# A change to a kernel

A Trainium2 kernel in Tile. Each change is traced through the code before it is run; then its result is given, and at the end why.

## The inputs

From the reference program:

~~~python
kernel_name = 'mk_adj_resnorm_d2_adj_1024_38a92d'
def setup_inputs(seed: int = 0):
    np.random.seed(seed)
    _w = jnp.asarray
    def _rec_inputs():
        import jax
        import jax.numpy as jnp
        _gk = jax.random.key(seed)
        x = -0.0003929 + 0.9999 * jax.random.normal(jax.random.fold_in(_gk, 1), (32, 512, 1024), jnp.float32)
        _w = (1.0 + jnp.arange(512, dtype=jnp.float32)) ** -0.5
        _w = _w / _w.mean()
        _pij = jnp.clip(0.0625 * _w[:, None] * _w[None, :], 0.0, 1.0)
        _a = jax.random.uniform(jax.random.fold_in(_gk, 2), (512, 512)) < _pij
        _a = jnp.logical_or(_a, jnp.swapaxes(_a, -1, -2))
        _a = jnp.logical_or(_a, jnp.eye(512, dtype=bool))
        _af = _a.astype(jnp.float32)
        _af = _af * jax.random.uniform(jax.random.fold_in(_gk, 3), (512, 512), jnp.float32, 0.05, 0.198159)
        adj = _af
        return x, adj
    x, adj = _rec_inputs()
    def _L0_gnn_setup():
        import jax, jax.numpy as jnp
        import numpy as np
        NEG_SLOPE = 0.01
        key = jax.random.key(seed)
        k1, k2, k3, k4, k5 = jax.random.split(key, 5)
        B, C, N, O = (32, 512, 1024, 512)
        x = jax.random.normal(k1, (B, C, N), dtype=jnp.float32)
        wq = jax.random.normal(k2, (C,), dtype=jnp.float32) * (1.0 / np.sqrt(C))
        wk = jax.random.normal(k3, (C,), dtype=jnp.float32) * (1.0 / np.sqrt(C))
        wm = jax.random.normal(k4, (O, C), dtype=jnp.float32) * (1.0 / np.sqrt(C))
        bm = jax.random.normal(k5, (O,), dtype=jnp.float32) * 0.01
        return {'x': x, 'wq': wq, 'wk': wk, 'wm': wm, 'bm': bm}
    _L0_gnn_all = _L0_gnn_setup()
    _L0_gnn_in = {k: v for k, v in _L0_gnn_all.items() if k in ('wq', 'wk', 'bm', )}
    del _L0_gnn_all
    def _L1_gnn_setup():
        import jax, jax.numpy as jnp
        import numpy as np
        DIM = 199
        K_HOP = 3
        def _khop_support(n, k):
            A = np.eye(n, dtype=np.float64)
            idx = np.arange(n)
            A[idx, (idx + 1) % n] = 1.0
            A[(idx + 1) % n, idx] = 1.0
            S = np.linalg.matrix_power(A, k)
            return (S > 0).astype(np.float32)
        key = jax.random.key(seed)
        kx, kk = jax.random.split(key)
        batch, n, f = (256, DIM, 1024)
        x = jax.random.normal(kx, (batch, n, f), dtype=jnp.float32)
        support = jnp.asarray(_khop_support(n, K_HOP))
        limit = float(np.sqrt(6.0 / (n + n)))
        kernel = jax.random.uniform(kk, (n, n), minval=-limit, maxval=limit, dtype=jnp.float32)
        bias = jnp.zeros((f,), dtype=jnp.float32)
        return {'x': x, 'support': support, 'kernel': kernel, 'bias': bias}
    _L1_gnn_all = _L1_gnn_setup()
    _L1_gnn_in = {k: v for k, v in _L1_gnn_all.items() if k in ('bias', )}
    del _L1_gnn_all
    return {
        "x": x,
        "adj": adj,
        "L0_gnn_wq": _L0_gnn_in["wq"],
        "L0_gnn_wk": _L0_gnn_in["wk"],
        "L0_gnn_bm": _L0_gnn_in["bm"],
        "L1_gnn_bias": _L1_gnn_in["bias"],
    }
~~~

## The kernel

This version passes the check below.

~~~python
from contextlib import ExitStack
import concourse.bass as bass
import concourse.tile as tile
from concourse import mybir
from concourse.masks import make_identity
from concourse._compat import with_exitstack
F32 = mybir.dt.float32
BF16 = mybir.dt.bfloat16
I8 = mybir.dt.int8
U32 = mybir.dt.uint32
AF = mybir.ActivationFunctionType
ALU = mybir.AluOpType
AX = mybir.AxisListType
NEG_SLOPE = 0.01
EPS = 1e-5
TINY = 2.0**-126
FAR = -1e30
@with_exitstack
def gat_gcn_resnorm_kernel(
    ctx: ExitStack,
    tc: tile.TileContext,
    x: bass.AP,
    adj: bass.AP,
    wq: bass.AP,
    wk: bass.AP,
    bm: bass.AP,
    bias: bass.AP,
    out: bass.AP,
):
    nc = tc.nc
    P = 128
    B, C, N = x.shape
    CT = C // P
    NT = N // P
    H = 512
    NH = N // H
    CE = C // 2 + 1
    ZW = C + 2
    G = P // 2
    RH = 60
    R = 2 * RH
    NB = N // R + 1
    LAST = N - (NB - 1) * R
    TL = 48
    NS = 2 * ((NB - 1) * RH + TL)
    const = ctx.enter_context(tc.tile_pool(name="const", bufs=1))
    xpool = ctx.enter_context(tc.tile_pool(name="xpool", bufs=12))
    tpool = ctx.enter_context(tc.tile_pool(name="tpool", bufs=2))
    gpool = ctx.enter_context(tc.tile_pool(name="gpool", bufs=1))
    ypool = ctx.enter_context(tc.tile_pool(name="ypool", bufs=4))
    vpool = ctx.enter_context(tc.tile_pool(name="vpool", bufs=4))
    junk = ctx.enter_context(tc.tile_pool(name="junk", bufs=1))
    small = ctx.enter_context(tc.tile_pool(name="small", bufs=3))
    ps_mm = ctx.enter_context(tc.tile_pool(name="ps_mm", bufs=3, space=bass.MemoryType.PSUM))
    ps_t = ctx.enter_context(tc.tile_pool(name="ps_t", bufs=1, space=bass.MemoryType.PSUM))
    dram = ctx.enter_context(tc.tile_pool(name="dram", bufs=1, space=bass.MemoryType.DRAM))
    ident = const.tile([P, P], F32, name="ident")
    make_identity(nc, ident)
    mhalf = const.tile([P, 1], F32, name="mhalf")
    nc.vector.memset(mhalf, -0.5)
    adj_sb = const.tile([P, CT, C], F32, name="adj_sb")
    nc.sync.dma_start(out=adj_sb, in_=adj.rearrange("(r p) c -> p r c", p=P))
    wq_sb = const.tile([P, CT], F32, name="wq_sb")
    nc.scalar.dma_start(out=wq_sb, in_=wq.rearrange("(t p) -> p t", p=P))
    wk_sb = const.tile([P, CT], F32, name="wk_sb")
    nc.scalar.dma_start(out=wk_sb, in_=wk.rearrange("(t p) -> p t", p=P))
    bm_sb = const.tile([P, CT], F32, name="bm_sb")
    nc.scalar.dma_start(out=bm_sb, in_=bm.rearrange("(t p) -> p t", p=P))
    bias_bc = const.tile([P, N], F32, name="bias_bc")
    nc.scalar.dma_start(out=bias_bc, in_=bias.partition_broadcast(P))
    tri = const.tile([P, 2, G], F32, name="tri")
    nc.vector.memset(tri, 1.0)
    for half in range(2):
        p0 = half * G
        nc.gpsimd.affine_select(
            out=tri[p0 : p0 + G, 0, :], in_=tri[p0 : p0 + G, 0, :], pattern=[[-2, G]],
            compare_op=ALU.is_ge, fill=0.0, base=half * RH, channel_multiplier=1,
        )
        nc.gpsimd.affine_select(
            out=tri[p0 : p0 + G, 1, :], in_=tri[p0 : p0 + G, 1, :], pattern=[[2, G]],
            compare_op=ALU.is_ge, fill=0.0, base=-2 - half * RH, channel_multiplier=-1,
        )
    nc.vector.memset(tri[:, :, 0:1], 1.0)
    for row, i in ((0, 0), (G, 1)):
        nc.vector.memset(tri[row : row + 1, i, :], 1.0)
        nc.vector.memset(tri[row : row + 1, 1 - i, :], 0.0)
    el = const.tile([P, 2], F32, name="el")
    nc.vector.memset(el[:, 0:1], 1.0)
    nc.vector.memset(el[:, 1:2], NEG_SLOPE)
    nc.vector.memset(el[0:1, :], 0.0)
    nc.vector.memset(el[G : G + 1, :], 0.0)
    nel = const.tile([P, 2], F32, name="nel")
    nc.vector.tensor_scalar(nel, el, -1.0, None, ALU.mult)
    first = const.tile([P, 2 * N - P], BF16, name="first")
    nc.vector.memset(first, TINY)
    nc.gpsimd.affine_select(
        out=first, in_=first, pattern=[[-1, 2 * N - P]], compare_op=ALU.is_ge,
        fill=0.0, base=N - P - 1, channel_multiplier=1,
    )
    zrow = const.tile([P, NT, ZW], F32, name="zrow")
    zs = const.tile([P, NB, ZW], F32, name="zs")
    nc.vector.memset(zs, 0.0)
    nc.vector.memset(zs[:, :, 0:1], FAR)
    nc.vector.memset(zs[:, :, C + 1 : ZW], 1.0)
    for row in (0, G):
        nc.vector.memset(zs[row : row + 1, :, C + 1 : ZW], 0.0)
    xs = {}
    def load(b, ct):
        xt = xpool.tile([P, N], F32, name=f"x_{b}_{ct}", tag="x")
        nc.sync.dma_start(out=xt, in_=x[b, ct * P : (ct + 1) * P, :])
        xs.setdefault(b, []).append(xt)
    for b in range(3):
        for ct in range(CT):
            load(b, ct)
    tdb = [dram.tile([3 * NS, ZW], F32, name=f"td{i}", tag=f"td{i}") for i in range(2)]
    for td in tdb:
        nc.sync.dma_start(
            out=td.rearrange("(s u) c -> s u c", u=3)[N:NS, 0, :], in_=zs[P + N - NS : P, 0, :]
        )
        odd = td.rearrange("(s w u) c -> s w (u c)", w=2, u=3)
        for r in range(0, NS // 2, P):
            n = min(P, NS // 2 - r)
            nc.sync.dma_start(
                out=odd[r : r + n, 1, ZW : 3 * ZW],
                in_=zs[0:n, 0:2, :].rearrange("p j c -> p (j c)"),
            )
    wmT = const.tile([P, CT, ZW], F32, name="wmT")
    for ct in range(CT):
        pt = ps_mm.tile([P, C], F32, name=f"pt_{ct}", tag="mm")
        for ot in range(CT):
            nc.tensor.transpose(
                pt[:, ot * P : (ot + 1) * P], adj_sb[:, ot, ct * P : (ct + 1) * P], ident
            )
        if ct % 2:
            nc.scalar.copy(wmT[:, ct, 1 : C + 1], pt)
        else:
            nc.vector.tensor_copy(wmT[:, ct, 1 : C + 1], pt)
    nc.vector.tensor_copy(wmT[:, :, 0], wq_sb)
    nc.vector.tensor_copy(wmT[:, :, C + 1], wk_sb)
    w1 = adj_sb
    nc.vector.tensor_tensor(w1, adj_sb, adj_sb, ALU.mult)
    for ct in range(CT):
        nc.vector.tensor_tensor(
            w1[:, ct, ct * P : (ct + 1) * P], w1[:, ct, ct * P : (ct + 1) * P], ident, ALU.add
        )
    info = {}
    ys = {}
    vs = {}
    ranks = {}
    due = {}
    gs = {}
    us = {}
    ops = {}
    zps = {}
    tabs = {}
    tds = {}
    mixes = {}
    bws = {}
    def project(b, nt, part):
        xb = xs[b]
        if part == 0:
            zps[b, nt] = ps_mm.tile([P, 2, H], F32, name=f"zp_{b}_{nt}", tag="mm")
        zp = zps[b, nt]
        for ct in range(part * CT // 2, (part + 1) * CT // 2):
            for h in range(2):
                nc.tensor.matmul(
                    zp[:, h, 0:CE],
                    xb[ct][:, nt * P : (nt + 1) * P],
                    wmT[:, ct, h * CE : (h + 1) * CE],
                    start=(ct == 0),
                    stop=(ct == CT - 1),
                )
        if part == 1:
            nc.scalar.copy(
                zrow[:, nt, :].rearrange("p (h c) -> p h c", h=2), zps.pop((b, nt))[:, :, 0:CE]
            )
    def spread(b):
        qb = ps_mm.tile([P, N], F32, name=f"qb_{b}", tag="mm")
        for nt in range(NT):
            nc.tensor.transpose(
                qb[:, nt * P : (nt + 1) * P], zrow[:, nt, 0:1].to_broadcast([P, P]), ident
            )
        qs = junk.tile([P, N], F32, name=f"qs_{b}", tag="qs")
        nc.scalar.copy(qs, qb)
        kc = small.tile([P, NT], F32, name=f"kc_{b}", tag="kc")
        nc.vector.tensor_copy(kc, zrow[:, :, C + 1])
        nc.vector.memset(zrow[:, :, C + 1], 1.0)
        td = tdb[b % 2]
        rank = small.tile([P, NT], F32, name=f"rank_{b}", tag="rank")
        ranki = small.tile([P, NT], U32, name=f"ranki_{b}", tag="ranki")
        sgn = small.tile([P, NT], F32, name=f"sgn_{b}", tag="sgn")
        qmax = small.tile([P, 1], F32, name=f"qmax_{b}", tag="qmax")
        bw = small.tile([P, 2], F32, name=f"bw_{b}", tag="bw")
        ranks[b] = (rank, ranki)
        tds[b] = td
        bws[b] = bw
        info[b] = (qs, kc, sgn, qmax)
    def place(b, nt):
        rank, ranki = ranks[b]
        qs = info[b][0]
        o = N - P - nt * P
        lt = junk.tile([P, N], I8, name=f"lt_{b}_{nt}", tag="lt")
        nc.vector.scalar_tensor_tensor(
            lt, qs, zrow[:, nt, 0:1], first[:, o : o + N],
            ALU.subtract, ALU.is_lt, accum_out=rank[:, nt : nt + 1],
        )
        nc.vector.tensor_scalar(ranki[:, nt : nt + 1], rank[:, nt : nt + 1], 3.0, None, ALU.mult)
    def send(b, nt):
        td, ranki = tds[b], ranks[b][1]
        sc = nc.gpsimd.indirect_dma_start(
            out=td[:, :],
            out_offset=bass.IndirectOffsetOnAxis(ap=ranki[:, nt : nt + 1], axis=0),
            in_=zrow[:, nt, :],
            in_offset=None,
            bounds_check=3 * N - 3,
            oob_is_err=False,
        )
        tc.declare_no_dep(sc.ins, group=f"sc_{b}", reason="ranks are distinct")
        tc.add_to_no_dep_group(f"sc_{b}", sc.ins)
    def order(b, nt):
        place(b, nt)
        send(b, nt)
    def top(b):
        qs, kc, sgn, qmax = info[b]
        nc.vector.tensor_reduce(qmax, qs, AX.X, ALU.max)
        nc.vector.tensor_scalar(bws[b], nel, qmax, None, ALU.mult)
    def count(b, nt):
        qs, kc, sgn, qmax = info[b]
        sg = junk.tile([P, N], I8, name=f"sg_{b}_{nt}", tag="sg")
        nc.scalar.activation(
            sg, qs, AF.Sign, bias=kc[:, nt : nt + 1], accum_out=sgn[:, nt : nt + 1]
        )
    def share(b):
        qs, kc, sgn, qmax = info[b]
        half = small.tile([P, NT], U32, name=f"half_{b}", tag="half")
        nc.vector.tensor_scalar(half, sgn, -0.25, 0.25 * N - 0.25, ALU.mult, ALU.add)
        idx = small.tile([P, NT], U32, name=f"idx_{b}", tag="idx")
        nc.vector.tensor_scalar(idx, half, 2.0, None, ALU.mult)
        t = small.tile([P, 2, NT], F32, name=f"tk_{b}", tag="tk")
        nc.vector.tensor_scalar(t[:, 0, :], kc, qmax, 0.0, ALU.add, ALU.min)
        nc.vector.tensor_scalar(t[:, 1, :], kc, qmax, 0.0, ALU.add, ALU.max)
        tl = small.tile([P, NT], F32, name=f"tl_{b}", tag="tl")
        nc.vector.scalar_tensor_tensor(tl, t[:, 0, :], NEG_SLOPE, t[:, 1, :], ALU.mult, ALU.add)
        ac = small.tile([P, NT, 3], F32, name=f"ac_{b}", tag="ac")
        nc.scalar.activation(ac[:, :, 1], t[:, 0, :], AF.Exp, scale=1.0 - NEG_SLOPE)
        nc.scalar.activation(ac[:, :, 2], t[:, 1, :], AF.Exp, scale=NEG_SLOPE - 1.0)
        info[b] = (idx, ac, kc, tl)
    def fetch(b):
        zd = tds[b].rearrange("(s u) c -> s u c", u=3)
        full = zd[0 : (NB - 1) * R, 0, :].rearrange("(j q p) c -> q p j c", q=2, p=RH)
        for half in range(2):
            r = (NB - 1) * R + half * RH
            n = min(RH, N - r)
            nc.sync.dma_start(
                out=zs[half * G + 1 : half * G + 1 + n, NB - 1, :], in_=zd[r : r + n, 0, :]
            )
        for j0, j1 in ((0, 2), (NB - 2, NB - 1), (2, NB - 2)):
            for half in range(2):
                nc.sync.dma_start(
                    out=zs[half * G + 1 : half * G + 1 + RH, j0:j1, :],
                    in_=full[half, :, j0:j1, :],
                )
    def weigh(b, part):
        bw = bws[b]
        if part == 0:
            w = small.tile([P, 2, NB], F32, name=f"w_{b}", tag="w")
            lt = junk.tile([P, 2, NB, G], F32, name=f"lw_{b}", tag="lw")
            tabs[b] = (lt, w)
        lt, w = tabs[b]
        some = ((NB - 2, NB), (0, 2)) if part == 0 else ((0, NB - 2), (2, NB))
        for i, (j0, j1) in enumerate(some):
            nc.scalar.activation(
                w[:, i, j0:j1], zs[:, j0:j1, 0], AF.Exp,
                bias=bw[:, i : i + 1], scale=el[:, i : i + 1],
            )
        for i, (j0, j1) in enumerate(some):
            nc.vector.tensor_tensor(
                lt[:, i, j0:j1],
                tri[:, i, :].unsqueeze(1).to_broadcast([P, j1 - j0, G]),
                w[:, i, j0:j1].unsqueeze(2).to_broadcast([P, j1 - j0, G]),
                ALU.mult,
            )
    def table(b, step):
        lt, td = tabs[b][0], tds[b].rearrange("(s w u) c -> s w u c", w=2, u=3)
        tp = ps_t.tile([P, 2, H], F32, name=f"tp_{b}_{step}", tag="t")
        js = (NB - 1 - step, step)
        for h in range(2):
            for i, j in enumerate(js):
                nc.tensor.matmul(
                    tp[i * G : (i + 1) * G, h, 0:CE], lt[:, i, j, :],
                    zs[:, j, h * CE : (h + 1) * CE], start=True, stop=True,
                )
        ts = tpool.tile([P, ZW], F32, name=f"ts_{b}_{step}", tag="ts")
        nc.scalar.copy(ts.rearrange("p (h c) -> p h c", h=2), tp[:, :, 0:CE])
        for i, j in enumerate(js):
            to = j - 1 + 2 * i
            if 0 <= to < NB and i == 0:
                nc.gpsimd.tensor_copy(zs[0:1, to, 1:ZW], ts[0:1, 1:ZW])
            elif 0 <= to < NB:
                nc.scalar.copy(zs[G : G + 1, to, 1:ZW], ts[G : G + 1, 1:ZW])
        for i, j in enumerate(js):
            n = RH if j < NB - 1 else TL
            nc.sync.dma_start(
                out=td[j * RH : j * RH + n, 0, 1 + i, :], in_=ts[i * G + 1 : i * G + 1 + n, :]
            )
    def pick(b, mt):
        idx = info[b][0]
        if mt == 0:
            gs[b] = gpool.tile([P, NT, 3 * ZW], F32, name=f"g_{b}", tag="g")
        nc.gpsimd.indirect_dma_start(
            out=gs[b][:, mt, :],
            out_offset=None,
            in_=tds[b].rearrange("(s u) c -> s (u c)", u=3),
            in_offset=bass.IndirectOffsetOnAxis(ap=idx[:, mt : mt + 1], axis=0),
            bounds_check=N,
            oob_is_err=False,
        )
    def shares(b, k0=0, k1=NT):
        idx, ac, kc, tl = info[b]
        if k0 == 0:
            g = gs.pop(b).rearrange("p k (u c) -> p k u c", u=3)
            ra = small.tile([P, NT, 3], F32, name=f"ra_{b}", tag="ra")
            mixes[b] = (g, ra)
        g, ra = mixes[b]
        n, ks = k1 - k0, slice(k0, k1)
        t = small.tile([P, NT], F32, name=f"s_{b}_{k0}", tag="s")[:, 0:n]
        den = small.tile([P, NT], F32, name=f"den_{b}_{k0}", tag="den")[:, 0:n]
        nc.vector.tensor_tensor(t, g[:, ks, 0, 0], kc[:, ks], ALU.add)
        nc.vector.scalar_tensor_tensor(t, t, NEG_SLOPE, t, ALU.mult, ALU.max)
        nc.vector.tensor_tensor(t, t, tl[:, ks], ALU.subtract)
        nc.scalar.activation(ac[:, ks, 0], t, AF.Exp)
        nc.vector.tensor_tensor(ra[:, ks], g[:, ks, :, C + 1], ac[:, ks], ALU.mult)
        nc.vector.tensor_reduce(den, ra[:, ks], AX.X, ALU.add)
        nc.vector.reciprocal(den, den)
        nc.vector.tensor_tensor(
            ra[:, ks], ac[:, ks], den.unsqueeze(2).to_broadcast([P, n, 3]), ALU.mult
        )
    def scale(b, some):
        g, ra = mixes[b]
        for k in some:
            u = g[:, k, 1, 1 : C + 1]
            nc.scalar.activation(u, u, AF.Copy, scale=ra[:, k, 1:2])
    def gain(b, some):
        g, ra = mixes[b]
        for k in some:
            u = g[:, k, 1, 1 : C + 1]
            for i in (2, 0):
                nc.vector.scalar_tensor_tensor(
                    u, g[:, k, i, 1 : C + 1], ra[:, k, i : i + 1], u, ALU.mult, ALU.add
                )
            us.setdefault(b, []).append(u)
    def stats(key, t):
        who = "_".join(str(i) for i in key)
        st = small.tile([P, NH, 6], F32, name=f"st_{who}", tag="st")
        for h in range(NH):
            nc.vector.bn_stats(st[:, h, :], t[:, h * H : (h + 1) * H])
        mv = small.tile([P, 2], F32, name=f"mv_{who}", tag="mv")
        nc.vector.bn_aggr(mv, st)
        due[key] = [t, mv]
    def root(*key):
        mv = due[key][1]
        rs = small.tile([P, 1], F32, name="rs_" + "_".join(str(i) for i in key), tag="rs")
        nc.gpsimd.tensor_scalar(rs, mv[:, 1:2], EPS, None, ALU.add)
        nc.gpsimd.tensor_tensor(rs, rs, mhalf, ALU.pow)
        due[key].append(rs)
    def shift(*key):
        t, mv, rs = due[key]
        nb = small.tile([P, 1], F32, name="nb_" + "_".join(str(i) for i in key), tag="nb")
        nc.vector.scalar_tensor_tensor(nb, mv[:, 0:1], -1.0, rs, ALU.mult, ALU.mult)
        due[key].append(nb)
    def apply(*key):
        t, mv, rs, nb = due.pop(key)
        nc.scalar.activation(t, t, AF.Identity, bias=nb, scale=rs)
    def turn(b, ot):
        ub = us[b]
        op = ps_mm.tile([P, N], F32, name=f"op_{b}_{ot}", tag="mm")
        for mt in range(NT):
            nc.tensor.transpose(
                op[:, mt * P : (mt + 1) * P], ub[mt][:, ot * P : (ot + 1) * P], ident
            )
        t = ypool.tile([P, N], F32, name=f"y_{b}_{ot}", tag="y")
        nc.scalar.activation(t, op, AF.Relu, bias=bm_sb[:, ot : ot + 1])
        ys.setdefault(b, []).append(t)
    def join(b, ot):
        if ot > 0:
            shift(0, b, ot - 1)
        t = ys[b][ot]
        nc.vector.tensor_tensor(t, t, xs[b][ot], ALU.add)
        stats((0, b, ot), t)
        if ot > 0:
            apply(0, b, ot - 1)
    def layer1(b, mt, h):
        yt = ys[b]
        if h == 0:
            ops[b, mt] = ps_mm.tile([P, N], F32, name=f"o1_{b}_{mt}", tag="mm")
        op = ops[b, mt]
        for ct in range(CT):
            nc.tensor.matmul(
                op[:, h * H : (h + 1) * H],
                w1[:, ct, mt * P : (mt + 1) * P],
                yt[ct][:, h * H : (h + 1) * H],
                start=(ct == 0),
                stop=(ct == CT - 1),
            )
    def layer1g(b, mts, ct):
        yt = ys[b]
        for mt in mts:
            if ct == 0:
                ops[b, mt] = ps_mm.tile([P, N], F32, name=f"o1_{b}_{mt}", tag="mm")
            for h in range(NH):
                nc.tensor.matmul(
                    ops[b, mt][:, h * H : (h + 1) * H],
                    w1[:, ct, mt * P : (mt + 1) * P],
                    yt[ct][:, h * H : (h + 1) * H],
                    start=(ct == 0),
                    stop=(ct == CT - 1),
                )
    def stats1(b, mt):
        t = vpool.tile([P, N], F32, name=f"v_{b}_{mt}", tag="v")
        nc.vector.tensor_tensor(t, ops.pop((b, mt)), bias_bc, ALU.add)
        stats((1, b, mt), t)
        vs[b, mt] = t
    def store(b, mt):
        nc.sync.dma_start(out=out[b, mt * P : (mt + 1) * P, :], in_=vs.pop((b, mt)))
    def last(b, mt):
        op = ops.pop((b, mt))
        t = vpool.tile([P, N], F32, name=f"v_{b}_{mt}", tag="v")
        st = small.tile([P, NH, 6], F32, name=f"st_1_{b}_{mt}", tag="st")
        mv = small.tile([P, 2], F32, name=f"mv_1_{b}_{mt}", tag="mv")
        halves = [slice(h * H, (h + 1) * H) for h in range(NH)]
        for h, some in enumerate(halves):
            nc.vector.tensor_tensor(t[:, some], op[:, some], bias_bc[:, some], ALU.add)
            nc.vector.bn_stats(st[:, h, :], t[:, some])
            if h == 0:
                shift(1, b, mt - 1)
                apply(1, b, mt - 1)
                store(b, mt - 1)
        nc.vector.bn_aggr(mv, st)
        due[1, b, mt] = [t, mv]
        root(1, b, mt)
        shift(1, b, mt)
        t, mv, rs, nb = due.pop((1, b, mt))
        nc.scalar.activation(t[:, halves[0]], t[:, halves[0]], AF.Identity, bias=nb, scale=rs)
        nc.vector.tensor_scalar(
            t[:, halves[1]], t[:, halves[1]], rs, nb, ALU.mult, ALU.add
        )
        for some in halves:
            nc.sync.dma_start(out=out[b, mt * P : (mt + 1) * P, some], in_=t[:, some])
    def begin():
        for z in range(NT):
            project(0, z, 0)
            project(0, z, 1)
        spread(0)
        for nt in range(NT):
            order(0, nt)
        top(0)
        fetch(0)
        for z in range(NT):
            project(1, z, 0)
            project(1, z, 1)
            count(0, z)
        share(0)
        weigh(0, 0)
        weigh(0, 1)
        spread(1)
        for z in range(NT):
            project(2, z, 0)
            if 2 * z < NB:
                table(0, 2 * z)
            if z < NT // 2:
                order(1, 2 * z)
            project(2, z, 1)
            if 2 * z + 1 < NB:
                table(0, 2 * z + 1)
            if z < NT // 2:
                order(1, 2 * z + 1)
            if z == NT // 2:
                for mt in range(NT):
                    pick(0, mt)
                top(1)
                fetch(1)
            if z >= NT // 2:
                for nt in range(3 * z - 12, min(3 * z - 9, NT)):
                    count(1, nt)
        spread(2)
        share(1)
    def opening():
        place(2, 0)
        weigh(1, 0)
        place(2, 1)
        place(2, 2)
        table(1, 0)
        table(1, 1)
        weigh(1, 1)
        shares(0, 0, NT // 2)
        for k in range(NT // 2):
            scale(0, [k])
            gain(0, [k])
            if k % 2:
                table(1, 2 + k // 2)
        shares(0, NT // 2, NT)
        for k in range(NT // 2, NT):
            scale(0, [k])
            gain(0, [k])
            if k % 2:
                table(1, 2 + k // 2)
        for nt in range(3):
            send(2, nt)
        for ot in range(CT):
            turn(0, ot)
            if ot < NB - 6:
                table(1, 6 + ot)
            join(0, ot)
            root(0, 0, ot)
            load(3, ot)
        shift(0, 0, CT - 1)
        apply(0, 0, CT - 1)
        for mt in range(NT):
            pick(1, mt)
        for nt in range(3, NT):
            place(2, nt)
            send(2, nt)
        for nt in range(NT):
            count(2, nt)
        top(2)
        fetch(2)
        for ct in range(CT):
            layer1g(0, range(CT - 1), ct)
        for mt in range(CT - 1):
            stats1(0, mt)
            root(1, 0, mt)
        for ct in range(CT):
            layer1g(0, (CT - 1,), ct)
        shift(1, 0, 0)
        apply(1, 0, 0)
    def slot(s):
        new, mid, old = s + 2, s + 1, s - 1
        tz = NT // 2
        for z in range(NT):
            step = 2 * (z - tz)
            project(new, z, 0)
            if z == 0:
                stats1(old, CT - 1)
                shares(s)
                shift(1, old, 1)
                shift(1, old, 2)
                scale(s, range(NT // 2))
            if step >= 0:
                table(mid, step)
            if z == 6:
                root(0, s, 1)
                turn(s, 2)
            project(new, z, 1)
            if z == 0:
                root(1, old, CT - 1)
                apply(1, old, 1)
                gain(s, range(2))
                store(old, 0)
                store(old, 1)
            if z == 1:
                gain(s, range(2, NT // 2))
                scale(s, range(NT // 2, NT))
                apply(1, old, 2)
                store(old, 2)
            if z == 2:
                shift(1, old, CT - 1)
                weigh(mid, 0)
                weigh(mid, 1)
                gain(s, range(NT // 2, 6))
                apply(1, old, CT - 1)
                store(old, CT - 1)
            if z == 3:
                gain(s, range(6, NT))
                share(mid)
            if z == 5:
                root(0, s, 0)
            if z in (4, 5):
                turn(s, z - 4)
            if z == 6:
                turn(s, 3)
            if step >= 0:
                table(mid, step + 1)
            if z in (4, 5):
                join(s, z - 4)
            if z == 6:
                join(s, 2)
                root(0, s, 2)
                join(s, 3)
                root(0, s, 3)
            if z == 7:
                shift(0, s, CT - 1)
                apply(0, s, CT - 1)
            if new + 1 < B and z in (5, 6):
                load(new + 1, z - 5)
        table(mid, NB - 1)
        spread(new)
        if new + 1 < B:
            for ct in (2, 3):
                load(new + 1, ct)
        for h in range(CT * NH):
            layer1(s, h // NH, h % NH)
            if h < 3:
                for nt in range(3 * h, min(3 * h + 3, NT)):
                    order(new, nt)
                    count(new, nt)
            if h == 2:
                stats1(s, 0)
                root(1, s, 0)
                top(new)
            if h == 3:
                for mt in range(NT):
                    pick(mid, mt)
                fetch(new)
            if h == 4:
                stats1(s, 1)
                root(1, s, 1)
                shift(1, s, 0)
                apply(1, s, 0)
            if h == 6:
                stats1(s, 2)
                root(1, s, 2)
            if h == 6 and new == B - 1:
                weigh(new, 0)
                weigh(new, 1)
                table(new, 0)
    def end():
        s, mid, old = B - 2, B - 1, B - 3
        table(mid, 1)
        stats1(old, CT - 1)
        root(1, old, CT - 1)
        shares(s, 0, NT // 2)
        for k in range(NT // 2):
            scale(s, [k])
            gain(s, [k])
            if k % 2:
                table(mid, 2 + k // 2)
        shares(s, NT // 2, NT)
        for k in range(NT // 2, NT):
            scale(s, [k])
            gain(s, [k])
            if k % 2:
                table(mid, 2 + k // 2)
        for mt in range(1, CT):
            shift(1, old, mt)
            apply(1, old, mt)
        for mt in range(CT):
            store(old, mt)
        share(mid)
        for ot in range(CT):
            turn(s, ot)
            if ot < NB - 6:
                table(mid, 6 + ot)
            join(s, ot)
            root(0, s, ot)
        shift(0, s, CT - 1)
        apply(0, s, CT - 1)
        for mt in range(NT):
            pick(mid, mt)
        for ct in range(CT):
            layer1g(s, range(CT - 1), ct)
        for mt in range(CT - 1):
            stats1(s, mt)
            root(1, s, mt)
        for ct in range(CT):
            layer1g(s, (CT - 1,), ct)
        for mt in range(CT - 1):
            shift(1, s, mt)
        for k0, k1 in ((0, 4), (4, 6), (6, NT)):
            shares(mid, k0, k1)
            scale(mid, range(k0, k1))
            gain(mid, range(k0, k1))
            if k0 == 4:
                stats1(s, CT - 1)
                root(1, s, CT - 1)
                apply(1, s, 0)
                apply(1, s, 1)
        for ot in range(CT):
            turn(mid, ot)
            join(mid, ot)
            root(0, mid, ot)
        shift(0, mid, CT - 1)
        apply(0, mid, CT - 1)
        shift(1, s, CT - 1)
        apply(1, s, 2)
        apply(1, s, CT - 1)
        for mt in range(CT):
            store(s, mt)
        for ct in range(CT):
            layer1g(mid, range(CT - 1), ct)
        for ct in range(CT):
            layer1g(mid, (CT - 1,), ct)
        for mt in range(CT - 1):
            stats1(mid, mt)
            root(1, mid, mt)
            if mt > 0:
                shift(1, mid, mt - 1)
                apply(1, mid, mt - 1)
                store(mid, mt - 1)
        last(mid, CT - 1)
    with tc.manual_schedule():
        begin()
        opening()
        for s in range(1, B - 2):
            slot(s)
        end()
_INS = ["x", "adj", "L0_gnn_wq", "L0_gnn_wk", "L0_gnn_bm", "L1_gnn_bias"]
_OUTS = [((32, 512, 1024), "float32")]
def kernel(**inputs):
    import numpy as _np
    import concourse.bacc as _bacc
    import concourse.tile as _tile
    from concourse import mybir as _mybir
    from concourse.bass_utils import run_bass_kernel_spmd as _run
    nc = _bacc.Bacc("TRN2", target_bir_lowering=False, num_devices=1)
    arrays, args = {}, []
    for name in _INS:
        a = _np.ascontiguousarray(inputs[name])
        arrays[f"in_{name}_dram"] = a
        args.append(nc.dram_tensor(f"in_{name}_dram", a.shape, _mybir.dt.from_np(a.dtype), kind="ExternalInput").ap())
    for i, (shape, dtype) in enumerate(_OUTS):
        dt = _mybir.dt.from_np(_np.dtype(dtype))
        args.append(nc.dram_tensor(f"out_{i}_dram", shape, dt, kind="ExternalOutput").ap())
    with _tile.TileContext(nc) as tc:
        gat_gcn_resnorm_kernel(tc, *args)
    r = _run(nc, [arrays], core_ids=[0])
    got = tuple(r.results[0][f"out_{i}_dram"] for i in range(len(_OUTS)))
    return got[0]
~~~

## The check

Each version is built for the chip and then run in the instruction-level simulator with its race detector on. The run must end, and the outputs must be finite and agree with the reference within bounds. A version can fail by a data race, a semaphore race, a deadlock, NaN or inf, wrong values, a read of memory that it has not written, or a refusal by the build. The simulator fills memory that was never written with NaN and refuses most reads of bytes that still belong to an earlier tile. Tile gives a tile its slot at its first write; tiles of one tag take their slots in the order in which the code first writes them, while other ready work may be reordered; a deadlock over slots is found when the kernel is built.

## Change 1, to the kernel above

~~~diff
--- before.py
+++ after.py
@@ -389,32 +389,22 @@
         stats((0, b, ot), t)
         if ot > 0:
             apply(0, b, ot - 1)
-    def layer1(b, mt, h):
+    def layer1(b, mt, h, cts=range(CT)):
         yt = ys[b]
-        if h == 0:
+        if (b, mt) not in ops:
             ops[b, mt] = ps_mm.tile([P, N], F32, name=f"o1_{b}_{mt}", tag="mm")
-        op = ops[b, mt]
-        for ct in range(CT):
+        for ct in cts:
             nc.tensor.matmul(
-                op[:, h * H : (h + 1) * H],
+                ops[b, mt][:, h * H : (h + 1) * H],
                 w1[:, ct, mt * P : (mt + 1) * P],
                 yt[ct][:, h * H : (h + 1) * H],
                 start=(ct == 0),
                 stop=(ct == CT - 1),
             )
     def layer1g(b, mts, ct):
-        yt = ys[b]
         for mt in mts:
-            if ct == 0:
-                ops[b, mt] = ps_mm.tile([P, N], F32, name=f"o1_{b}_{mt}", tag="mm")
             for h in range(NH):
-                nc.tensor.matmul(
-                    ops[b, mt][:, h * H : (h + 1) * H],
-                    w1[:, ct, mt * P : (mt + 1) * P],
-                    yt[ct][:, h * H : (h + 1) * H],
-                    start=(ct == 0),
-                    stop=(ct == CT - 1),
-                )
+                layer1(b, mt, h, (ct,))
     def stats1(b, mt):
         t = vpool.tile([P, N], F32, name=f"v_{b}_{mt}", tag="v")
         nc.vector.tensor_tensor(t, ops.pop((b, mt)), bias_bc, ALU.add)
@@ -531,133 +521,125 @@
             root(1, 0, mt)
         for ct in range(CT):
             layer1g(0, (CT - 1,), ct)
-        shift(1, 0, 0)
-        apply(1, 0, 0)
+        shares(1, 0, NT // 2)
+        scale(1, range(NT // 2))
+        gain(1, range(NT // 2))
     def slot(s):
         new, mid, old = s + 2, s + 1, s - 1
-        tz = NT // 2
+        tz, oz = NT // 2, NT // 2 - 1
         for z in range(NT):
-            step = 2 * (z - tz)
+            step, ot = 2 * (z - tz), z - oz
             project(new, z, 0)
             if z == 0:
+                for mt in range(CT - 1):
+                    shift(1, old, mt)
                 stats1(old, CT - 1)
-                shares(s)
-                shift(1, old, 1)
-                shift(1, old, 2)
-                scale(s, range(NT // 2))
             if step >= 0:
                 table(mid, step)
-            if z == 6:
-                root(0, s, 1)
-                turn(s, 2)
+            if ot == 0:
+                turn(s, ot)
+            if 0 < ot <= CT:
+                root(0, s, ot - 1)
             project(new, z, 1)
             if z == 0:
                 root(1, old, CT - 1)
+                shares(s, NT // 2, NT)
+                apply(1, old, 0)
+            if z == 1:
+                scale(s, (4, 5))
+                gain(s, (4, 5))
+                shift(1, old, CT - 1)
                 apply(1, old, 1)
-                gain(s, range(2))
-                store(old, 0)
-                store(old, 1)
-            if z == 1:
-                gain(s, range(2, NT // 2))
-                scale(s, range(NT // 2, NT))
-                apply(1, old, 2)
-                store(old, 2)
             if z == 2:
-                shift(1, old, CT - 1)
                 weigh(mid, 0)
                 weigh(mid, 1)
-                gain(s, range(NT // 2, 6))
-                apply(1, old, CT - 1)
-                store(old, CT - 1)
-            if z == 3:
-                gain(s, range(6, NT))
-                share(mid)
-            if z == 5:
-                root(0, s, 0)
-            if z in (4, 5):
-                turn(s, z - 4)
-            if z == 6:
-                turn(s, 3)
+                scale(s, (6, 7))
+                gain(s, (6, 7))
+                apply(1, old, 2)
+            if 0 < ot < CT:
+                turn(s, ot)
             if step >= 0:
                 table(mid, step + 1)
-            if z in (4, 5):
-                join(s, z - 4)
-            if z == 6:
-                join(s, 2)
-                root(0, s, 2)
-                join(s, 3)
-                root(0, s, 3)
-            if z == 7:
+            if 0 <= ot < CT:
+                join(s, ot)
+            if z == 3:
+                share(mid)
+                apply(1, old, CT - 1)
+            if ot == CT:
                 shift(0, s, CT - 1)
                 apply(0, s, CT - 1)
-            if new + 1 < B and z in (5, 6):
-                load(new + 1, z - 5)
+            if z < CT:
+                store(old, z)
+            if new + 1 < B and 0 < ot <= CT:
+                load(new + 1, ot - 1)
+        spread(new)
+        layer1(s, 0, 0, range(0, CT // 2))
         table(mid, NB - 1)
-        spread(new)
-        if new + 1 < B:
-            for ct in (2, 3):
-                load(new + 1, ct)
+        layer1(s, 0, 0, range(CT // 2, CT))
         for h in range(CT * NH):
-            layer1(s, h // NH, h % NH)
+            if h > 0:
+                layer1(s, h // NH, h % NH)
             if h < 3:
                 for nt in range(3 * h, min(3 * h + 3, NT)):
-                    order(new, nt)
+                    place(new, nt)
                     count(new, nt)
+                    if h == 0:
+                        send(new, nt)
             if h == 2:
+                for mt in range(NT):
+                    pick(mid, mt)
+                for nt in range(3, NT):
+                    send(new, nt)
                 stats1(s, 0)
                 root(1, s, 0)
                 top(new)
-            if h == 3:
-                for mt in range(NT):
-                    pick(mid, mt)
                 fetch(new)
             if h == 4:
                 stats1(s, 1)
                 root(1, s, 1)
-                shift(1, s, 0)
-                apply(1, s, 0)
             if h == 6:
                 stats1(s, 2)
                 root(1, s, 2)
-            if h == 6 and new == B - 1:
-                weigh(new, 0)
-                weigh(new, 1)
-                table(new, 0)
+                shares(mid, 0, NT // 2)
+                scale(mid, range(NT // 2))
+                gain(mid, range(NT // 2))
     def end():
         s, mid, old = B - 2, B - 1, B - 3
-        table(mid, 1)
+        for mt in range(CT - 1):
+            shift(1, old, mt)
         stats1(old, CT - 1)
         root(1, old, CT - 1)
-        shares(s, 0, NT // 2)
-        for k in range(NT // 2):
-            scale(s, [k])
-            gain(s, [k])
-            if k % 2:
-                table(mid, 2 + k // 2)
         shares(s, NT // 2, NT)
         for k in range(NT // 2, NT):
             scale(s, [k])
             gain(s, [k])
             if k % 2:
-                table(mid, 2 + k // 2)
-        for mt in range(1, CT):
-            shift(1, old, mt)
-            apply(1, old, mt)
-        for mt in range(CT):
-            store(old, mt)
+                apply(1, old, k // 2 - 2)
+        weigh(mid, 0)
+        shift(1, old, CT - 1)
+        weigh(mid, 1)
         share(mid)
         for ot in range(CT):
             turn(s, ot)
-            if ot < NB - 6:
-                table(mid, 6 + ot)
+            if ot > 0:
+                table(mid, ot - 1)
             join(s, ot)
             root(0, s, ot)
+            if ot < 2:
+                apply(1, old, 2 + ot)
+        for mt in range(CT):
+            store(old, mt)
         shift(0, s, CT - 1)
         apply(0, s, CT - 1)
+        step = CT - 1
+        for ct in range(CT):
+            for mt in range(CT - 1):
+                layer1g(s, (mt,), ct)
+                if mt < 2 and step < NB:
+                    table(mid, step)
+                    step += 1
         for mt in range(NT):
             pick(mid, mt)
-        for ct in range(CT):
-            layer1g(s, range(CT - 1), ct)
         for mt in range(CT - 1):
             stats1(s, mt)
             root(1, s, mt)
@@ -665,15 +647,14 @@
             layer1g(s, (CT - 1,), ct)
         for mt in range(CT - 1):
             shift(1, s, mt)
-        for k0, k1 in ((0, 4), (4, 6), (6, NT)):
-            shares(mid, k0, k1)
-            scale(mid, range(k0, k1))
-            gain(mid, range(k0, k1))
-            if k0 == 4:
-                stats1(s, CT - 1)
-                root(1, s, CT - 1)
-                apply(1, s, 0)
-                apply(1, s, 1)
+        stats1(s, CT - 1)
+        root(1, s, CT - 1)
+        for k0 in range(0, NT, 2):
+            shares(mid, k0, k0 + 2)
+            scale(mid, range(k0, k0 + 2))
+            gain(mid, range(k0, k0 + 2))
+            if k0 < 6:
+                apply(1, s, k0 // 2)
         for ot in range(CT):
             turn(mid, ot)
             join(mid, ot)
@@ -681,7 +662,6 @@
         shift(0, mid, CT - 1)
         apply(0, mid, CT - 1)
         shift(1, s, CT - 1)
-        apply(1, s, 2)
         apply(1, s, CT - 1)
         for mt in range(CT):
             store(s, mt)
~~~

### Trace

1. Hunks in order.
- `layer1` gains `cts`, and creates its `mm` PSUM tile on `(b, mt) not in ops`. `layer1g` now calls it.
- `opening` drops `shift/apply(1, 0, 0)` and adds the first half of `shares/scale/gain(1)` (tags `s`, `den`, `ra`; tile `g`).
- `slot` moves shifts, applies and stores of `old` to z=0..3, `turn/join(s, ot)` to z=3..6, loads to z=4..7, `spread` before `table(mid, 8)`, and splits `layer1(s,0,0)` around that table. `place` and `send` are separated, picks move to h=2, and the first half of `shares(mid)` goes to h=6. `weigh(new)` and `table(new, 0)` for the last batch are removed.
- `end` gets `weigh(mid)`, tables 0..8 spread over turns and `layer1g`, and `shares(mid)` in four pairs. Tags touched: `rs`, `nb`, `mv`, `mm`, `t`, `x`, `g`, `v`.

2. Constants: CT=4, NT=8, NB=1024//120+1=9, so tables run 0..8. `small` has 3 slots per tag, `x` 12, `v` 4, `y` 4, `mm` 3 (two banks each), `t` 1 (two banks), 8 banks in all.

3. `layer1` bookkeeping. Could a popped key be recreated late? `stats1(s,0)` pops at h=2, after h=0,1; `stats1(s,1)` at h=4, after h=2,3; `stats1(s,2)` at h=6, after h=4,5. (s,3) is made at h=6, filled at h=7, popped in the next slot at z=0. No call follows its pop.

4. Split accumulation. `layer1(s,0,0,range(0,2))` issues ct=0 (start) and 1, `table(mid,8)` writes the `ps_t` banks, then ct=2,3 follow with stop at 3. Half h=0 is one whole 2 KiB bank, and half h=1 starts only afterwards in the other bank. A start clears only its own bank's bits, as the Trainium skill's PSUM page says, so the open sum survives. `layer1g` with `cts=(ct,)` emits the same matmuls as before.

5. `mm` slots. At z=0, `op(old,3)` and `zp` are live: 2. At z=3, `turn(s,0)` sits between the two halves of `project`: `zp` plus `op`, 2. Then `qb`, `ops(s,0)`; at h=2 ops 0 and 1; at h=4 ops 1 and 2. In `end`, three `ops(s,0..2)` open after the turns, and `ops(s,3)` opens after `stats1(s,0..2)`. Never more than three.

6. `mv`. Layer phase: stats for (1,s,0..2) occupy all three, unshifted. The next slot begins with `shift(1, old, mt)` for 0..2 before `stats1(old, CT - 1)`, which frees them. `end` does the same. At z=3 `join(s,0)` finds `mv(1,old,3)` released by the shift at z=1.

7. `rs`. Three are live after h=6: (1,s,0..2). At z=0 `root(1, old, CT - 1)` needs a fourth, but `apply(1, old, 0)`, the reader that frees one, comes later in the code. Deadlock? GpSimd stands at root(3) until ScalarE runs apply(0). Ahead of apply(0) on ScalarE are the `zrow` copy and the `shares(s,4,8)` Exp. The Exp needs VectorE work on `g`, gathered by picks earlier in GpSimd's order, plus `kc` and `tl`. apply(0) needs `nb_0`, shifted earlier on VectorE. None of those needs root(3), so no cycle exists between engines. Would the builder's slot allocation tolerate a release written later in code? The printed `before` code has this shape in `end`: roots (1,s,0..2), three shifts, then `root(1, s, CT - 1)` followed by `apply(1, s, 0)`. Since other ready work can proceed on other engines, the release is reached.

8. The same question in the new `end`. For old: root(3), `shares(s,4,8)`, scale/gain 4 and 5, then `apply(1,old,0)` at k=5 (5//2-2=0) and apply(1) at k=7. For s: root(3), then `shares(mid,0,2)`, scale, gain, apply(1,s,0). Scale is ScalarE and gain VectorE; all picks precede. No GpSimd operation behind root(3) is required.

9. `nb` slots. z=0 holds nb 0,1,2; apply(0) precedes `shift(1,old,3)` at z=1. In `end`, applies 0 and 1 precede shift 3. At ot=0 the `rs` tag holds old2, old3, (0,s,0): three, then apply(1,old,2). At ot=1, `shift(0,s,0)` sees only nb old3. For mid, `rs(1,s,3)` plus at most two (0,mid,·) are live. Counts fit.

10. Dictionary order in `due`. `join(s,ot)` at z=ot+3 calls `shift(0,s,ot-1)`; its `root(0,s,ot-1)` ran earlier in that same z (`0 < ot <= CT`). z=7: root(3), then `shift(0,s,3)` and apply. Every apply unpacks four entries. Stores: z=0..3 store `old` z after applies at z=0,1,2,3, each in the same z.

11. Loads. `load(new+1, ot-1)` at z=4..7 reuses the slot of `x(s,ot-1)`, last read by `join(s,ot-1)` at z=3..6. Projection of s ended two slots earlier. Each load therefore has its release behind it.

12. Place, send, pick. Sends 0..2 follow their own `place`; sends 3..7 follow places 3..7. Picks of mid read `tdb[mid % 2]`, sends write `tdb[new % 2]`, different buffers. The no-dependence group covers only sends of one batch, and `opening` already interleaves picks between sends. Does pick(mid) precede a table store? `table(mid,8)` is issued before the h loop, and the pick's read of `td` is a tracked dependence. `fetch(new)` follows all sends and all reads of `zs` by `table(mid,8)`.

13. Gather tile `g`, one slot. `pick(mid,0)` at h=2 needs `turn(s,3)` (z=6) finished: earlier. `shares(mid,0,4)` at h=6 pops `gs` and sets `mixes`; `shares(s,4,8)` at z=0 uses `mixes`. Gains append 0..3, then 4,5 (z=1), 6,7 (z=2), so `us[s]` has eight entries before `turn(s,0)` at z=3. For slot(1), `opening` did picks, and `share(1)` ran in `begin`.

14. `spread(new)` before `table(mid,8)`: `qs` (one slot) had its last reader in the previous layer phase and `share` reads `qmax`, not `qs`. `kc(s)` ends at z=0, so three `kc` slots suffice. The table reads `zs`, not `zrow`.

15. Removed `weigh/table(new,0)`: `end` does `weigh(mid,0)` and `weigh(mid,1)`, then tables 0..2 at ot=1..3. From `step = CT - 1` = 3, mt 0,1 over ct give 3..8, exactly nine in order, each carry row written before its next table. Picks come after table 8, and `share(mid)` earlier.

16. Forecast: no fault found. The riskiest new place is the fourth `rs` per slot, written before `apply(1, old, 0)`; it is closed by that apply's inputs being independent of root(3) and by the equal shape in the `before` version's `end`. Tile generates the semaphores, and the arithmetic is unchanged. A residual doubt is how the builder's slot allocation copes with more intervening work.

Verdict before the run: it passes the check (chance of passing: 87 in 100).

### Result

The version passed the check. It also gave the right result on a Trainium2 chip.

## Why change 1 passed

A near version deadlocked:

~~~text
DeadlockException: Deadlock detected!
Tile mv_1_0_3_1255 (needed by I-1256, InstBNStatsAggregate from kernel.py::358) is waiting for a slot of tag 'mv' of pool 'small' (bufs=3); all of that tag's slots are held by mv_1_0_0_1188, mv_1_0_1_1198, mv_1_0_2_1208.
Tile op_1_0_1336 (needed by I-1337, InstMatmult from kernel.py::378) is waiting for a slot of tag 'mm' of pool 'ps_mm' (bufs=3); all of that tag's slots are held by zp_3_1_1283, zp_3_2_1303, zp_3_3_1331.
If the tiles on a line above must be live at the same time, raise bufs= for their tag or give some of them another tag.
  line 704, in kernel: with _tile.TileContext(nc) as tc:
~~~

From that version to this one:

~~~diff
--- before.py
+++ after.py
@@ -532,8 +532,7 @@
             project(new, z, 0)
             if z == 0:
+                for mt in range(CT - 1):
+                    shift(1, old, mt)
                 stats1(old, CT - 1)
-                shift(1, old, 0)
-                shift(1, old, 1)
-                shift(1, old, 2)
             if step >= 0:
                 table(mid, step)
@@ -607,9 +606,9 @@
     def end():
         s, mid, old = B - 2, B - 1, B - 3
+        for mt in range(CT - 1):
+            shift(1, old, mt)
         stats1(old, CT - 1)
         root(1, old, CT - 1)
         shares(s, NT // 2, NT)
-        for mt in range(CT - 1):
-            shift(1, old, mt)
         for k in range(NT // 2, NT):
             scale(s, [k])
~~~

The `mv` tag of `small` has 3 slots. The layer phase runs `stats1` and `root` for (1, s, 0..2) and, after the change, no `shift`, so each `mv` is still to be read at `mv[:, 0:1]`. In the next slot `for mt in range(CT - 1): shift(1, old, mt)` runs on VectorE before `stats1(old, CT - 1)`, so a slot is free for the fourth `mv`.

The near version put `stats1(old, CT - 1)` first. Its `bn_aggr` needs a slot, while the releasing shifts stand behind it on VectorE under `manual_schedule`. The message names exactly this: `mv_1_0_3` waits on `mv_1_0_0`, `mv_1_0_1`, `mv_1_0_2`. The wait of `op_1_0` on three `zp_3` tiles is likely a consequence: ScalarE, stuck behind VectorE's results, cannot drain them. The near `end` has the same order, for (1, old, 3); its failure there is not run separately.

In the original kernel `shift(1, 0, 0)` in `opening` and `shift(1, s, 0)` at h=4 had already freed one `mv`. The deciding rule, a release behind its waiter in one engine's order, comes from the code and the message.

The trace in hindsight. Step 6 decided it: three unshifted `mv` tiles, freed by the three shifts placed ahead of `stats1(old, CT - 1)`, in both `slot` and `end`. Step 5's "Never more than three" does not hold for the unchanged last batch if tiles are counted in the written order: in `end`, `layer1g(mid, (CT - 1,), ct)` opens a fourth `mm` sum before `stats1(mid, 0)` is written. That wait is harmless, because `stats1(mid, 0)` runs on VectorE and does not need the fourth sum. Step 16 ranks the fourth `rs` as riskiest, whereas the near version broke on `mv`. The pass settles the doubt left there: the build accepts `root(1, old, CT - 1)` written before `apply(1, old, 0)`, because that apply runs on ScalarE and does not wait for that root. Step 7 leans partly on the same shape in the earlier `end`, but also gives that independence of inputs.

To carry over. When a change delays the last reader of a pooled tile, count the live tiles of that tag at the next allocation, and, under `manual_schedule`, check that a releasing reader, if it stands on the same engine, comes before the instruction that needs the slot.
